# A change to a kernel

A Trainium2 kernel in raw Bass. Each change is traced through the code before it is run; then its result is given, and at the end why.

## The inputs

The reference program's inputs, by name, type and shape:

~~~text
L0_attn_x: float32 [8, 1024, 512]
L0_attn_W_qk: float32 [512, 1024]
L0_attn_b_qk: float32 [1024]
L0_attn_W_v: float32 [512, 512]
L0_attn_b_v: float32 [512]
L0_attn_W_out: float32 [512, 512]
L0_attn_b_out: float32 [512]
L0_attn_ln_gamma: float32 [512]
L0_attn_ln_beta: float32 [512]
L0_ffn_W_r: float32 [512, 512]
L0_ffn_W_k: float32 [512, 512]
L0_ffn_W_v: float32 [512, 512]
L0_ffn_mu_r: float32 [512]
L0_ffn_mu_k: float32 [512]
~~~

## The kernel

This version passes the check below. Parts that the changes do not touch are left out, as marked.

~~~python
from contextlib import ExitStack
import concourse.bass as bass
from concourse import mybir
F32 = mybir.dt.float32
F32R = mybir.dt.float32r
ALU = mybir.AluOpType
ACT = mybir.ActivationFunctionType
AX_X = mybir.AxisListType.X
P = 128
B, T, C = 8, 1024, 512
HEADS, DH = 8, 64
KC = C // P
TT = T // P
HALF = T // 2
V_ROWS = [1, 4, 7, 10]
XHATS = 4
EPS = 1e-5
RSQRT2 = 2.0 ** -0.5
SCALE = DH ** -0.5
def f32(ap):
# ... lines 21 to 30 stand in the diff
            return ctx.enter_context(nc.sbuf_tensor(name, shape, dt))
        def sem(name):
            return ctx.enter_context(nc.semaphore(name))
        wqk_hi = sb("wqk_hi", [P, KC, HEADS, 2, DH], F32R)
        wqk_lo = sb("wqk_lo", [P, KC, HEADS, 2, DH], F32R)
        wv_hi = sb("wv_hi", [P, KC, C], F32R)
        wv_lo = sb("wv_lo", [P, KC, C], F32R)
        bqk = sb("bqk", [P, HEADS])
        bv = sb("bv", [P, C])
        xT_hi = sb("xT_hi", [P, KC, T], F32R)
        xT_lo = sb("xT_lo", [P, KC, T], F32R)
        qA = [sb(f"qA{i}", [P, T], F32R) for i in range(2)]
        kA = [sb(f"kA{i}", [P, T], F32R) for i in range(2)]
        qB = [sb(f"qB{i}", [DH + 1, T], F32R) for i in range(2)]
        kB = [sb(f"kB{i}", [DH + 1, T], F32R) for i in range(2)]
        v = sb("v", [P, TT, C])
        probs = sb("probs", [P, TT, T])
        acc = sb("acc", [P, T])
        half_max = sb("half_max", [P, TT, 2])
        neg_max = sb("neg_max", [P, TT])
        max_row = sb("max_row", [TT, P], F32R)
        ones = sb("ones", [P, DH])
        sums_sq = sb("sums_sq", [32, 32])
        inv_sq = sb("inv_sq", [32, 32])
        inv_cols = sb("inv_cols", [P, HALF])
        sums = inv_cols
        oT = [sb(f"oT{i}", [P, HALF]) for i in range(2)]
        xb = stage[:, :, :, :].rearrange("p a k n -> p (a k) n")
        xhat = [sb(f"xhat{i}", [P, C]) for i in range(XHATS)]
        bn6 = sb("bn6", [P, TT, 6])
        mean_var = sb("mean_var", [P, TT, 2])
        rstd = sb("rstd", [P, TT])
        neg_half = sb("neg_half", [P, TT])
        eps = sb("eps", [P, TT])
        raw_area = probs[:, :, :].rearrange("p a b -> p (a b)")
# ... lines 66 to 76 stand in the diff
            return ps_misc[:, :]
        wqk_in = [sem(f"wqk_in{i}") for i in range(KC)]
        wv_in = sem("wv_in")
        b_in = sem("b_in")
        pass2_in = sem("pass2_in")
        bqk_done = sem("bqk_done")
        wq_scaled = sem("wq_scaled")
        wq_hi_done = sem("wq_hi_done")
        wq_lo_done = sem("wq_lo_done")
        wk_hi_done = sem("wk_hi_done")
        wk_lo_done = sem("wk_lo_done")
        wv_hi_done = sem("wv_hi_done")
        wv_lo_done = sem("wv_lo_done")
        x_in = [sem(f"x_in{i}") for i in range(4)]
        bn_done = sem("bn_done")
# ... lines 92 to 97 left out
        xT_hi_done = sem("xT_hi_done")
        xT_lo_done = sem("xT_lo_done")
        qk_done = sem("qk_done")
        qk_hi_done = sem("qk_hi_done")
        q_dup_in = [sem(f"q_dup_in{i}") for i in range(2)]
        k_dup_in = [sem(f"k_dup_in{i}") for i in range(2)]
        k_lo_done = sem("k_lo_done")
# ... lines 105 to 107 left out
        rows_done = sem("rows_done")
        max_done = sem("max_done")
        neg_max_done = sem("neg_max_done")
        max_turned = sem("max_turned")
        max_row_done = sem("max_row_done")
# ... lines 113 to 115 left out
        acc_done = sem("acc_done")
        sum_done = sem("sum_done")
        pv_done = sem("pv_done")
        sum_copied = sem("sum_copied")
        sums_in = sem("sums_in")
        recip_done = sem("recip_done")
        inv_out = sem("inv_out")
        inv_in = sem("inv_in")
        o_copied = sem("o_copied")
        o_done = sem("o_done")
        o_last = sem("o_last")
        oT_free = [sem(f"oT_free{i}") for i in range(2)]
        ident_set = sem("ident_set")
        ones_set = sem("ones_set")
# ... lines 130 to 137 stand in the diff
            @block.sync
            def _(sp):
                def load_x(b, i):
                    sp.dma_start(xb[:, 2 * i:2 * i + 2, :], x_tiles[b][:, 2 * i:2 * i + 2, :]).then_inc(x_in[i], 16)
                for i in range(4):
                    load_x(0, i)
                wqk_view = w_qk.rearrange("(k p) (h d s) -> k p h d s", p=P, h=HEADS, s=2)
                for kc in range(KC):
                    sp.dma_start(wqk_raw[:, kc], wqk_view[kc]).then_inc(wqk_in[kc], 16)
                bqk_view = b_qk.rearrange("(h d s) -> s d h", h=HEADS, s=2)
                for s in range(2):
                    sp.dma_start(bqk[s * DH:(s + 1) * DH, :], bqk_view[s], allow_slow_non_contiguous=True).then_inc(b_in, 16)
                sp.dma_start(wv_raw, w_v.rearrange("(k p) n -> p k n", p=P)).then_inc(wv_in, 16)
                sp.dma_start(bv[:, :], b_v.rearrange("(o n) -> o n", o=1).broadcast_to([P, C])).then_inc(b_in, 16)
                sp.dma_start(w_out_raw[:, :, :], w_out.rearrange("(k p) n -> p k n", p=P)).then_inc(pass2_in, 16)
                def copy_qk(b, h, half):
                    sp.wait_ge(qk_hi_done, 16 * b + 2 * h + half + 1)
                    cols = slice(half * HALF, (half + 1) * HALF)
                    i = h % 2
                    sp.dma_start(f32(qA[i][DH:P, cols]), f32(qA[i][0:DH, cols])).then_inc(q_dup_in[half], 16)
                    sp.dma_start(f32(kB[i][0:DH, cols]), f32(kA[i][DH:P, cols])).then_inc(k_dup_in[half], 16)
                def place_max_row(b, h):
                    sp.wait_ge(max_row_done, 8 * b + h + 1)
                    sp.dma_start(f32(qB[h % 2][DH:DH + 1, :]).rearrange("o (r n) -> o r n", r=TT),
                                 f32(max_row[:, :])).then_inc(max_row_in, 16)
                def square_sums(b, h):
                    sp.wait_ge(sum_copied, 8 * b + h + 1)
                    for half in range(2):
                        sp.dma_start(sums_sq[16 * half:16 * half + 16, :],
                                     sums[DH * half:DH * half + 1, :].rearrange("o (r n) -> o r n", r=16)).then_inc(sums_in, 16)
                def spread_inv(b, h):
                    sp.wait_ge(recip_done, 8 * b + h + 1)
                    sp.dma_start(inv_scratch[h % 2].rearrange("a (r n) -> (a r) n", r=16), inv_sq[:, :]).then_inc(inv_out, 16)
                    sp.wait_ge(inv_out, 128 * b + 16 * h + 16)
                    for half in range(2):
                        sp.dma_start(inv_cols[DH * half:DH * half + DH, :],
                                     inv_scratch[h % 2][half:half + 1, :].broadcast_to([DH, HALF])).then_inc(inv_in, 16)
                def store_o(b, h):
                    sp.wait_ge(o_done, 8 * b + h + 1)
                    for half in range(2):
                        sp.dma_start(o_scratch[b][half, h, :, :],
                                     oT[h % 2][half * DH:(half + 1) * DH, :]).then_inc(oT_free[h % 2], 16)
# ... lines 180 to 212 left out
                for half in range(2):
                    sp.dma_start(o_scratch[B - 1][half, HEADS - 1, :, :],
                                 oT[1][half * DH:(half + 1) * DH, :]).then_inc(oT_free[1], 16)
# ... lines 216 to 219 left out
            def _(pool):
                pool.memset(ident[:, :], 0.0).then_inc(ident_set, 1)
                pool.wait_ge(ident_set, 1)
                pool.affine_select(out=ident[:, :], in_=ident[:, :], compare_op=ALU.not_equal, fill=1.0, base=0,
# ... lines 224 to 257 left out
                def head(b, h, last):
# ... lines 259 to 262 left out
                    for j in range(1, TT):
# ... lines 264 to 273 left out
            def _(dve):
                dve.memset(ones[:, :], 1.0).then_inc(ones_set, 1)
                for i in range(2):
                    dve.memset(f32(kB[i][DH:DH + 1, :]), 1.0).then_inc(ones_set, 1)
# ... lines 278 to 281 left out
                def aggregate():
                    for t in range(TT):
                        ins = dve.bn_aggr(mean_var[:, t, :], bn6[:, t, :])
                    ins.then_inc(bn_done, 1)
                def keep_stats(b):
                    dve.wait_ge(rstd_done, b + 1)
                    dve.tensor_copy(ln1_stats[:, bass.ds(b * TT, TT), 0], mean_var[:, :, 0])
                    dve.tensor_copy(ln1_stats[:, bass.ds(b * TT, TT), 1], rstd[:, :]).then_inc(stats_kept, 1)
                def normalise(b, t):
                    if t >= XHATS:
                        dve.wait_ge(xhatT_done, 8 * b + t - XHATS + 1)
                    dve.tensor_scalar(xhat[t % XHATS][:, :], xb[:, t, :], mean_var[:, t, 0:1], rstd[:, t:t + 1],
                                      ALU.subtract, ALU.mult).then_inc(xhat_done, 1)
                def store_xT_lo(b, t, turned):
                    dve.wait_ge(xT_hi_done, 8 * b + t + 1)
                    cols = slice(t * P, (t + 1) * P)
                    dve.tensor_tensor(xT_lo[:, :, cols], turned, f32(xT_hi[:, :, cols]),
                                      ALU.subtract).then_inc(xT_lo_done, 1)
                def store_qk_lo(b, h, half, ps=ps_misc):
                    dve.wait_ge(qk_hi_done, 16 * b + 2 * h + half + 1)
                    cols = slice(half * HALF, (half + 1) * HALF)
                    i, hd = h % 2, h % HEADS
                    dve.scalar_tensor_tensor(kA[i][0:DH, cols], ps[DH:P, :], bqk[DH:P, hd:hd + 1],
                                             f32(kA[i][DH:P, cols]), ALU.add, ALU.subtract).then_inc(k_lo_done, 1)
                    dve.scalar_tensor_tensor(qB[i][0:DH, cols], ps[0:DH, :], bqk[0:DH, hd:hd + 1],
                                             f32(qA[i][0:DH, cols]), ALU.add, ALU.subtract).then_inc(q_lo_done, 1)
                def store_v(b, t):
# ... lines 309 to 321 stand in the diff
                    dve.reciprocal(inv_sq[:, :], sums_sq[:, :]).then_inc(recip_done, 1)
                for t in range(TT):
                    stats(0, t)
                dve.wait_ge(bn_step, TT)
                aggregate()
                keep_stats(0)
                for t in range(TT):
                    normalise(0, t)
                    if t >= 2:
                        store_xT_lo(0, t - 2, first_turns[(t - 2) % 4])
                dve.wait_ge(b_in, 48)
                dve.tensor_scalar(bqk[0:DH, :], bqk[0:DH, :], SCALE, None, ALU.mult).then_inc(bqk_done, 1)
                for t in (TT - 2, TT - 1):
                    store_xT_lo(0, t, first_turns[t % 4])
# ... lines 336 to 344 stand in the diff
                    extra = not last
                    if extra and place == 5:
                        dve.wait_ge(bn_step, 8 * b + 16)
                    store_qk_lo(b, h + 1, 0)
                    if extra and 2 <= place <= 4:
                        for t in range(3 * place - 6, min(3 * place - 3, TT)):
# ... lines 351 to 385 stand in the diff
                    for t in range(2):
                        store_xT_lo(b + 1, t, turn_bank(t))
                    store_qk_lo(b, h + 1, 1)
                    for t in range(2, 4):
# ... lines 390 to 405 stand in the diff
                    for t in range(6, 8):
                        store_xT_lo(b + 1, t, turn_bank(t))
# ... lines 408 to 422 stand in the diff
                    if place == 0:
                        late_v_head(b, h)
                    elif place == 6 and not last:
                        turning_head(b, h)
                    elif place == 7 and not last:
                        early_v_head(b, h)
                    elif place == 7:
                        invert_sums(b, h - 1)
                    else:
                        plain_head(b, h, last)
                head(0, 0, False)
                head(0, 1, False)
                with dve.Fori(0, B - 1) as b:
                    for h in range(2, HEADS + 2):
                        head(b, h, False)
# ... lines 438 to 444 stand in the diff
            @block.scalar
            def _(act):
                def split_wqk(kc):
                    act.wait_ge(wqk_in[kc], 16)
                    act.activation(wqk_hi[:, kc, :, 1, :], wqk_raw[:, kc, :, :, 1], ACT.Copy).then_inc(wk_hi_done, 1)
                    act.activation(wqk_raw[:, kc, :, :, 0], wqk_raw[:, kc, :, :, 0], ACT.Copy,
                                   scale=SCALE).then_inc(wq_scaled, 1)
                    act.wait_ge(wq_scaled, kc + 1)
                    act.activation(wqk_hi[:, kc, :, 0, :], wqk_raw[:, kc, :, :, 0], ACT.Copy).then_inc(wq_hi_done, 1)
                def store_xT_hi(b, t, turned):
                    act.wait_ge(xhatT_done, 8 * b + t + 1)
                    act.activation(xT_hi[:, :, t * P:(t + 1) * P], turned, ACT.Copy).then_inc(xT_hi_done, 1)
                def store_qk_hi(b, h, half, ps=ps_misc):
                    act.wait_ge(qk_done, 16 * b + 2 * h + half + 1)
                    cols = slice(half * HALF, (half + 1) * HALF)
                    i, hd = h % 2, h % HEADS
                    act.activation(kA[i][DH:P, cols], ps[DH:P, :], ACT.Identity, bias=bqk[DH:P, hd:hd + 1])
                    act.activation(qA[i][0:DH, cols], ps[0:DH, :], ACT.Identity,
# ... lines 463 to 474 stand in the diff
                def exponent(b, h, first, end):
                    for j in range(first, end):
                        act.wait_ge(scores_done, 64 * b + 8 * h + j + 1)
                        if h >= 1:
                            act.wait_ge(acc_done, 56 * b + 7 * h - 7 + max(j, 1))
                        act.activation(probs[:, j, :], ps_st[j % 2][:, :], ACT.Exp).then_inc(exp_done, 1)
                for kc in range(KC - 1):
                    split_wqk(kc)
                for t in range(TT):
                    store_xT_hi(0, t, first_turns[t % 4])
                    if t == 1:
                        split_wqk(KC - 1)
                act.wait_ge(wv_in, 16)
                act.activation(wv_hi[:, :, :], wv_raw, ACT.Copy).then_inc(wv_hi_done, 1)
                act.wait_ge(bqk_done, 1)
                for half in range(2):
                    store_qk_hi(0, 0, half, (ps_misc, ps_o)[half])
                act.wait_ge(wq_lo_done, KC)
                act.wait_ge(wv_lo_done, 1)
                def plain_head(b, h, more):
# ... lines 495 to 501 left out
                    exponent(b, h, 0, TT)
                def turning_head(b, h):
# ... lines 504 to 516 left out
                    exponent(b, h, 4, TT)
                def early_v_head(b, h):
# ... lines 519 to 525 left out
                    exponent(b, h, 1, TT)
# ... lines 527 to 542 left out
            def _(pe):
                def turn_xhat(b, t, turned, bufs=XHATS):
                    pe.wait_ge(xhat_done, 8 * b + t + 1)
                    for k in range(KC):
                        ins = pe.transpose(turned[:, k, :], xhat[t % XHATS][:, k * P:(k + 1) * P], ident[:, :])
                    ins.then_inc(xhatT_done, 1)
                def project_qk(b, h, half, first, end, ps=ps_misc):
                    cols = slice(half * HALF, (half + 1) * HALF)
                    prods = [(w, xt, kc) for kc in range(KC) for w, xt in ((wqk_lo, xT_hi), (wqk_hi, xT_lo), (wqk_hi, xT_hi))]
                    for n in range(first, end):
                        w, xt, kc = prods[n]
                        ins = pe.matmul(ps[:, :], w[:, kc, h % HEADS, :, :].rearrange("p s d -> p (s d)"), xt[:, kc, cols],
                                        start=(n == 0), stop=(n == 11))
                    if end == 12:
                        ins.then_inc(qk_done, 1)
                def project_v(b, t):
                    prods = [(xt, w, kc) for kc in range(KC) for xt, w in ((xT_lo, wv_hi), (xT_hi, wv_lo), (xT_hi, wv_hi))]
                    for i, (xt, w, kc) in enumerate(prods):
                        ins = pe.matmul(v_bank(b, t), xt[:, kc, t * P:(t + 1) * P], w[:, kc, :], start=(i == 0), stop=(i == 11))
                    ins.then_inc(v_done, 1)
                def free_of_qk(b, h, half):
                    pe.wait_ge(q_lo_done, 16 * b + 2 * h + half + 1)
                def free_of_xhat(b, t):
                    pe.wait_ge(xT_hi_done, 8 * b + t + 1)
# ... lines 567 to 593 stand in the diff
                            pe.wait_ge(q_lo_done, 16 * b + 2 * h + 2)
                            for half in range(2):
                                pe.wait_ge(k_dup_in[half], 128 * b + 16 * h + 16)
                            pe.wait_ge(max_row_in, 128 * b + 16 * h + 16)
                        if h >= 1 or j >= 2:
                            pe.wait_ge(exp_done, 64 * b + 8 * h + j - 1)
                        tile = slice(j * P, (j + 1) * P)
                        for half in range(2):
                            cols = slice(half * HALF, (half + 1) * HALF)
                            pe.matmul(ps_st[j % 2][:, cols], kA[h % 2][:, tile], qA[h % 2][:, cols], start=True, stop=False)
                            ins = pe.matmul(ps_st[j % 2][:, cols], kB[h % 2][:, tile], qB[h % 2][:, cols], start=False, stop=True)
                        ins.then_inc(scores_done, 1)
                def p_at_v(b, h, first_tile):
                    hd = h % HEADS
                    if first_tile == 0 and h >= 1:
                        pe.wait_ge(o_copied, 8 * b + h)
                    for j in range(first_tile, first_tile + 4):
                        pe.wait_ge(exp_done, 64 * b + 8 * h + j + 1)
                        for half in range(2):
                            ins = pe.matmul(ps_o[half * DH:(half + 1) * DH, :], v[:, j, hd * DH:(hd + 1) * DH],
                                            probs[:, j, half * HALF:(half + 1) * HALF], start=(j == 0), stop=(j == TT - 1))
                    if first_tile == 4:
                        ins.then_inc(pv_done, 1)
                def sum_rows(b, h, all_max):
# ... lines 618 to 624 stand in the diff
                for t in range(TT):
                    if t >= 4:
                        free_of_xhat(0, t - 4)
                    turn_xhat(0, t, first_turns[t % 4])
                free_of_xhat(0, TT - 1)
                pe.wait_ge(wk_lo_done, KC)
                pe.wait_ge(wq_lo_done, KC)
                for half in range(2):
                    project_qk(0, 0, half, 0, 12, (ps_misc, ps_o)[half])
# ... lines 634 to 645 stand in the diff
                        sum_rows(b, h - 1, 8 * b + h + 1)
                    turn_max(b, h)
                def plain_head(b, h, last):
# ... lines 649 to 723 stand in the diff
                    project_qk(b, h + 1, 1, 0, 4)
                    pe.wait_ge(max_row_done, 8 * b + h + 1)
                    turn_xhat(b + 1, 0, turn_bank(0))
                    project_qk(b, h + 1, 1, 4, 8)
                    pe.wait_ge(sum_copied, 8 * b + h)
                    turn_xhat(b + 1, 1, turn_bank(1))
                    project_qk(b, h + 1, 1, 8, 12)
                    free_of_xhat(b + 1, 0)
                    turn_xhat(b + 1, 2, turn_bank(2))
                    scores(b, h, 0, 1)
                    free_of_xhat(b + 1, 1)
# ... lines 735 to 802 stand in the diff
                    p_at_v(b, h, 0)
                    scores(b, h, 6, 8)
                    p_at_v(b, h, 4)
                    pe.wait_ge(sum_copied, 8 * b + h)
                    sum_rows(b, h, 8 * b + h + 1)
                def head(b, h, last):
                    place = h % HEADS
                    if place == 0:
                        late_v_head(b, h)
                    elif place == 6 and not last:
                        turning_head(b, h)
                    elif place == 7 and not last:
                        early_v_head(b, h)
                    elif place == 7:
# ... lines 817 to 826 left out
def mix_pass(nc, x, o_scratch, w_out_raw, stage, b_out, gamma, beta, w_k, w_v, mu_r, mu_k, out, ln1_stats, ident):
    with ExitStack() as ctx:
        def sb(name, shape, dt=F32):
            return ctx.enter_context(nc.sbuf_tensor(name, shape, dt))
        def sem(name):
            return ctx.enter_context(nc.semaphore(name))
# ... lines 833 to 868 left out
        bank = [ctx.enter_context(nc.psum_tensor(f"bank{i}", [P, C], F32)) for i in range(8)]
        ps_y, ps_k, ps_r, ps_v = bank[0:2], bank[2:4], bank[4:6], bank[6:8]
        ps_turn = ps_y + ps_r
        WEIGHT_TURNS = [(0, 2), (2, 4), (4, 6), (6, 12)]
        def weight_bank(u):
            return bank[2 + u % 6][:, :]
# ... lines 875 to 929 left out
        with nc.Block() as block:
            @block.sync
            def _(sp):
# ... lines 933 to 946 left out
                def step(g, par, first, second):
                    if first and not (isinstance(g, int) and g == CHUNKS - 1):
# ... lines 949 to 959 left out
            def _(pool):
# ... lines 961 to 964 left out
                def step(g, par, first, second):
                    if first:
# ... lines 967 to 984 left out
            def _(dve):
# ... lines 986 to 1007 left out
                def aggregate(mv, done):
                    for t in range(NT):
                        ins = dve.bn_aggr(mv[:, t, :], bn6[:, t, :])
                    ins.then_inc(done, 1)
# ... lines 1012 to 1049 left out
                def step(g, par, first, second):
                    f = g - 1
                    if first:
# ... lines 1053 to 1060 left out
                    if second:
                        if not first:
                            mix_lo(f, "r")
                        activation_lo(f, 0)
                    if first:
# ... lines 1066 to 1071 left out
                    if first:
                        dve.wait_ge(rstd_y_done, g + 1)
                    for t in range(NT):
                        if first:
# ... lines 1076 to 1081 left out
                    more = first and not (isinstance(g, int) and g == CHUNKS - 1)
                    if first:
# ... lines 1084 to 1086 left out
                    if first:
# ... lines 1088 to 1103 left out
                    if first:
# ... lines 1105 to 1107 left out
                    if first:
# ... lines 1109 to 1111 left out
                    if first:
# ... lines 1113 to 1117 left out
            def _(act):
                def weight_hi(u):
                    n, kc = ("r", "k", "v")[u // KC], u % KC
                    act.wait_ge(w_turned, u + 1)
                    act.activation(hi[n][:, kc, :], weight_bank(u), ACT.Copy).then_inc(w_hi_done, 1)
                def split_o(g):
                    if not (isinstance(g, int) and g == 0):
                        act.wait_ge(o_in, 16 * g)
                    act.activation(o_hi[:, :, :], o_raw[:, :, :], ACT.Copy).then_inc(o_hi_done, 1)
                def mix_before(g, n, kc):
                    act.activation(mixed[:, kc, :], lnT[:, kc, 0:CHUNK], ACT.Copy,
                                   scale=mu1[n][:, kc:kc + 1]).then_inc(before_done[n], 1)
                def mix_hi(g, n, kc):
                    act.wait_ge(mixed_done[n], 4 * g + kc + 1)
                    act.activation(m_hi[n][:, kc, :], mixed[:, kc, :], ACT.Copy).then_inc(m_hi_done[n], 1)
                act.activation(hi["out"][:, :, :], raw["out"], ACT.Copy).then_inc(wo_split, 1)
                split_o(0)
                def step(g, par, first, second):
# ... lines 1136 to 1139 left out
                    if first:
# ... lines 1141 to 1154 left out
                    if first and not (isinstance(g, int) and g == CHUNKS - 1):
# ... lines 1156 to 1162 left out
                    if first:
                        for t in range(NT):
# ... lines 1165 to 1167 left out
                            act.activation(lnT[:, :, 1 + t * P:1 + (t + 1) * P],
                                           ps_turn[t][:, :].rearrange("p (k n) -> p k n", k=KC),
                                           ACT.Copy).then_inc(lnT_done, 1)
# ... lines 1171 to 1182 left out
            def _(pe):
                def turn_weight(u):
# ... lines 1185 to 1189 left out
                    for d in range(KC):
                        ins = pe.transpose(weight_bank(u)[:, d * P:(d + 1) * P], raw[n][:, d, kc * P:(kc + 1) * P],
                                           ident[:, :])
                    ins.then_inc(w_turned, 1)
                def product(out, a_hi, a_lo, b_hi, b_lo, a_cols, b_cols, done):
                    prods = [(a, b, kc) for kc in range(KC) for a, b in ((a_lo, b_hi), (a_hi, b_lo), (a_hi, b_hi))]
                    for i, (a, b, kc) in enumerate(prods):
                        ins = pe.matmul(out, a[:, kc, a_cols], b[:, kc, b_cols], start=(i == 0), stop=(i == len(prods) - 1))
                    ins.then_inc(done, 1)
                whole = slice(0, C)
                def value_product(f, t):
                    if t >= 2:
                        pe.wait_ge(rkv_done, 4 * f + t - 1)
                    product(ps_v[t % 2][:, :], act_hi, act_lo, hi["v"], lo["v"], slice(t * P, (t + 1) * P), whole, kv_done)
                def step(g, par, first, second):
# ... lines 1205 to 1207 left out
                    if first:
                        pe.wait_ge(o_hi_done, g + 1)
                        pe.wait_ge(o_lo_done, g + 1)
                        for t in range(NT):
# ... lines 1212 to 1215 left out
                            product(ps_y[t % 2][:, :], o_hi, o_lo, hi["out"], lo["out"], slice(t * P, (t + 1) * P), whole, y_done)
# ... lines 1217 to 1219 left out
                    if second:
                        pe.wait_ge(m_hi_done["k"], 4 * f + 4)
                        pe.wait_ge(m_lo_done["k"], 4 * f + 4)
                        for d in range(KC):
                            if d >= 2:
                                pe.wait_ge(relu_done, 4 * f + d - 1)
                            product(ps_k[d % 2][:, :], hi["k"], lo["k"], m_hi["k"], m_lo["k"], slice(d * P, (d + 1) * P), whole, k_done)
                        pe.wait_ge(m_hi_done["r"], 4 * f + 4)
                        pe.wait_ge(m_lo_done["r"], 4 * f + 4)
                        for t in range(NT):
                            if t >= 2:
                                pe.wait_ge(gate_done, 4 * f + t - 1)
                            product(ps_r[t % 2][:, :], m_hi["r"], m_lo["r"], hi["r"], lo["r"], slice(t * P, (t + 1) * P), whole, r_done)
                        pe.wait_ge(act_lo_done, 4 * f + 4)
                        value_product(f, 0)
                    if first:
                        for t in range(NT):
# ... lines 1237 to 1243 left out
                            for k in range(KC):
                                ins = pe.transpose(ps_turn[t][:, k * P:(k + 1) * P], y[:, t, k * P:(k + 1) * P], ident[:, :])
                            ins.then_inc(ln2_turned, 1)
# ... lines 1247 to 1252 left out
def seq_preln_block(nc, x, w_qk, b_qk, w_v, b_v, w_out, b_out, gamma, beta, w_r, w_k, w_v2, mu_r, mu_k, out):
    with ExitStack() as ctx:
        ident = ctx.enter_context(nc.sbuf_tensor("ident", [P, P], F32))
        ln1_stats = ctx.enter_context(nc.sbuf_tensor("ln1_stats", [P, B * TT, 2], F32))
        stage = ctx.enter_context(nc.sbuf_tensor("stage", [P, 2, KC, C], F32))
        w_out_raw = ctx.enter_context(nc.sbuf_tensor("w_out_raw", [P, KC, C], F32))
        o_scratch = nc.dram_tensor("o_scratch", [B, 2, HEADS, DH, HALF], F32, kind="Internal").ap()
        inv_scratch = nc.dram_tensor("inv_scratch", [2, 2, HALF], F32, kind="Internal").ap()
        attention_pass(nc, x, w_qk, b_qk, w_v, b_v, w_out, w_r, w_out_raw, stage, o_scratch, inv_scratch, ln1_stats, ident)
        mix_pass(nc, x, o_scratch, w_out_raw, stage, b_out, gamma, beta, w_k, w_v2, mu_r, mu_k, out, ln1_stats, ident)
# ... lines 1263 to 1279 left out
~~~

## The check

Each version is built for the chip and then run in the instruction-level simulator with its race detector on. The run must end, and the outputs must be finite and agree with the reference within bounds. A version can fail by a data race, a semaphore race, a deadlock, NaN or inf, wrong values, a read of memory that it has not written, or a refusal by the build. The simulator fills memory that was never written with NaN and refuses most reads of bytes that still belong to an earlier tile.

## Change 1, to the kernel above

~~~diff
--- before.py
+++ after.py
@@ -21,10 +21,10 @@
     return ap.bitcast(F32)
 def chunks_of(o_scratch):
     return o_scratch.rearrange("b c h d t -> (b c) (h d) t").rearrange("g (k p) t -> g p k t", p=P)
-def rows_of(j):
-    if j < 8:
-        return j % 4, j // 4
-    return 4 + (j - 8) // 2, j % 2
+def rows_of(m):
+    if m < 4:
+        return 2 * (m % 2), m // 2
+    return 4 + 2 * ((m - 4) // 2), m % 2
 def attention_pass(nc, x, w_qk, b_qk, w_v, b_v, w_out, w_r, w_out_raw, stage, o_scratch, inv_scratch, ln1_stats, ident):
     with ExitStack() as ctx:
         def sb(name, shape, dt=F32):
@@ -66,11 +66,12 @@
         wqk_raw = raw_area[:, 0:KC * 2 * C].rearrange("p (k h d s) -> p k h d s", k=KC, h=HEADS, s=2)
         wv_raw = raw_area[:, KC * 2 * C:KC * 3 * C].rearrange("p (k n) -> p k n", k=KC)
         ps_st = [ctx.enter_context(nc.psum_tensor(f"ps_st{i}", [P, T], F32)) for i in range(2)]
-        ps_max = [ctx.enter_context(nc.psum_tensor(f"ps_max{i}", [P, HALF], F32)) for i in range(2)]
+        ps_pair = ctx.enter_context(nc.psum_tensor("ps_pair", [P, 2, HALF], F32))
+        ps_max = [ps_pair[:, i, :] for i in range(2)]
         ps_o = ctx.enter_context(nc.psum_tensor("ps_o", [P, HALF], F32))
         ps_misc = ctx.enter_context(nc.psum_tensor("ps_misc", [P, HALF], F32))
         misc4 = ps_misc[:, :].rearrange("p (k n) -> p k n", k=KC)
-        first_turns = [misc4] + [ps[:, :].rearrange("p (k n) -> p k n", k=KC) for ps in (ps_max[0], ps_max[1], ps_o)]
+        first_turns = [misc4] + [ps.rearrange("p (k n) -> p k n", k=KC) for ps in (ps_max[0], ps_max[1], ps_o[:, :])]
         def v_bank(b, t):
             if isinstance(b, int) and b == 0 and t < 4:
                 return ps_st[t // 2][:, t % 2 * HALF:(t % 2 + 1) * HALF]
@@ -130,8 +131,8 @@
         stats_kept = sem("stats_kept")
         x_tiles = x.rearrange("b (t p) c -> b p t c", p=P)
         def turn_bank(t):
-            bank = ps_misc if t in (4, 5, 6) else ps_max[1] if t in (1, 3) else ps_max[0]
-            return bank[:, :].rearrange("p (k n) -> p k n", k=KC)
+            bank = ps_misc[:, :] if t in (4, 5, 6) else ps_max[1] if t in (1, 3) else ps_max[0]
+            return bank.rearrange("p (k n) -> p k n", k=KC)
         def has_next(b, h, ahead, last):
             return not (last and h + ahead >= HEADS)
         with nc.Block() as block:
@@ -309,13 +310,12 @@
                     dve.wait_ge(v_done, 8 * b + t + 1)
                     dve.tensor_tensor(v[:, t, :], v_bank(b, t), bv[:, :], ALU.add).then_inc(v_stored, 1)
                 def reduce_max(b, h, first, end):
-                    for j in range(first, end):
-                        r, kh = rows_of(j)
-                        dve.wait_ge(rows_done, 128 * b + 16 * h + j + 1)
-                        dve.tensor_reduce(half_max[:, r, kh:kh + 1], ps_max[(j + 1) % 2][:, :], AX_X,
-                                          ALU.max).then_inc(max_done, 1)
+                    for m in range(first, end):
+                        r, kh = rows_of(m)
+                        dve.wait_ge(rows_done, 64 * b + 8 * h + m + 1)
+                        dve.tensor_reduce(half_max[:, r:r + 2, kh], ps_pair[:, :, :], AX_X, ALU.max).then_inc(max_done, 1)
                 def join_max(b, h):
-                    dve.wait_ge(max_done, 128 * b + 16 * h + 16)
+                    dve.wait_ge(max_done, 64 * b + 8 * h + 8)
                     dve.tensor_reduce(neg_max[:, :], half_max[:, :, :], AX_X, ALU.max, negate=True).then_inc(neg_max_done, 1)
                 def invert_sums(b, h):
                     dve.wait_ge(sums_in, 256 * b + 32 * h + 32)
@@ -336,9 +336,9 @@
                 for half in range(2):
                     store_qk_lo(0, 0, half, (ps_misc, ps_o)[half])
                 for t in range(4):
-                    reduce_max(0, 0, 3 * t, 3 * t + 3)
+                    reduce_max(0, 0, t, t + 1)
                     store_v(0, t)
-                reduce_max(0, 0, 12, 16)
+                reduce_max(0, 0, 4, 8)
                 join_max(0, 0)
                 def plain_head(b, h, last):
                     place = h % HEADS
@@ -351,35 +351,33 @@
                             stats(b + 1, t)
                     if extra and place == 5:
                         aggregate()
-                    reduce_max(b, h + 1, 0, 3)
+                    reduce_max(b, h + 1, 0, 2)
                     store_qk_lo(b, h + 1, 1)
-                    reduce_max(b, h + 1, 3, 4)
                     if h >= 1:
                         invert_sums(b, h - 1)
-                    reduce_max(b, h + 1, 4, 10)
+                    reduce_max(b, h + 1, 2, 5)
                     if extra and place == 5:
                         keep_stats(b + 1)
                         for t in range(4):
                             normalise(b + 1, t)
-                    reduce_max(b, h + 1, 10, 16)
+                    reduce_max(b, h + 1, 5, 8)
                     join_max(b, h + 1)
                 def late_v_head(b, h):
                     bb = b + h // HEADS
                     store_qk_lo(b, h + 1, 0)
-                    reduce_max(b, h + 1, 0, 3)
+                    reduce_max(b, h + 1, 0, 2)
                     store_qk_lo(b, h + 1, 1)
-                    reduce_max(b, h + 1, 3, 4)
                     if h >= 1:
                         invert_sums(b, h - 1)
-                    reduce_max(b, h + 1, 4, 7)
+                    reduce_max(b, h + 1, 2, 4)
                     store_v(bb, 4)
-                    reduce_max(b, h + 1, 7, 9)
+                    reduce_max(b, h + 1, 4, 5)
                     store_v(bb, 5)
-                    reduce_max(b, h + 1, 9, 10)
+                    reduce_max(b, h + 1, 5, 6)
                     store_v(bb, 6)
-                    reduce_max(b, h + 1, 10, 12)
+                    reduce_max(b, h + 1, 6, 7)
                     store_v(bb, 7)
-                    reduce_max(b, h + 1, 12, 16)
+                    reduce_max(b, h + 1, 7, 8)
                     join_max(b, h + 1)
                 def turning_head(b, h):
                     store_qk_lo(b, h + 1, 0)
@@ -390,16 +388,15 @@
                         store_xT_lo(b + 1, t, turn_bank(t))
                     normalise(b + 1, 4)
                     normalise(b + 1, 5)
-                    reduce_max(b, h + 1, 0, 2)
+                    reduce_max(b, h + 1, 0, 1)
                     store_xT_lo(b + 1, 4, turn_bank(4))
-                    reduce_max(b, h + 1, 2, 4)
+                    reduce_max(b, h + 1, 1, 2)
                     invert_sums(b, h - 1)
-                    reduce_max(b, h + 1, 4, 5)
                     store_xT_lo(b + 1, 5, turn_bank(5))
-                    reduce_max(b, h + 1, 5, 7)
+                    reduce_max(b, h + 1, 2, 3)
                     normalise(b + 1, 6)
                     normalise(b + 1, 7)
-                    reduce_max(b, h + 1, 7, 16)
+                    reduce_max(b, h + 1, 3, 8)
                     join_max(b, h + 1)
                 def early_v_head(b, h):
                     store_qk_lo(b, h + 1, 0)
@@ -408,15 +405,15 @@
                     reduce_max(b, h + 1, 0, 1)
                     invert_sums(b, h - 1)
                     store_qk_lo(b, h + 1, 1)
-                    reduce_max(b, h + 1, 1, 7)
+                    reduce_max(b, h + 1, 1, 4)
                     store_v(b + 1, 0)
-                    reduce_max(b, h + 1, 7, 9)
+                    reduce_max(b, h + 1, 4, 5)
                     store_v(b + 1, 1)
-                    reduce_max(b, h + 1, 9, 11)
+                    reduce_max(b, h + 1, 5, 6)
                     store_v(b + 1, 2)
-                    reduce_max(b, h + 1, 11, 13)
+                    reduce_max(b, h + 1, 6, 7)
                     store_v(b + 1, 3)
-                    reduce_max(b, h + 1, 13, 16)
+                    reduce_max(b, h + 1, 7, 8)
                     join_max(b, h + 1)
                 def head(b, h, last):
                     place = h % HEADS
@@ -438,7 +435,7 @@
                 for h in range(2, HEADS):
                     head(B - 1, h, True)
                 dve.wait_ge(sum_done, 8 * B)
-                dve.reciprocal(xhat[0][:, :], ps_max[1][:, :]).then_inc(recip_done, 1)
+                dve.reciprocal(xhat[0][:, :], ps_max[1]).then_inc(recip_done, 1)
                 dve.wait_ge(recip_done, 8 * B)
                 dve.wait_ge(oT_free[1], 16 + 128 * B - 32)
                 dve.tensor_tensor(oT[1][:, :], ps_o[:, :], xhat[0][:, :], ALU.mult).then_inc(o_last, 1)
@@ -463,12 +460,12 @@
                                    bias=bqk[0:DH, hd:hd + 1]).then_inc(qk_hi_done, 1)
                 def store_max_row(b, h):
                     act.wait_ge(max_turned, 8 * b + h + 1)
-                    act.activation(max_row[:, :], ps_max[0][0:TT, 0:P], ACT.Copy).then_inc(max_row_done, 1)
+                    act.activation(max_row[:, :], ps_pair[0:TT, 0, 0:P], ACT.Copy).then_inc(max_row_done, 1)
                 def store_o(b, h):
                     act.wait_ge(sum_done, 8 * b + h + 1)
                     if h >= 1:
                         act.wait_ge(o_done, 8 * b + h)
-                    act.activation(sums[:, :], ps_max[1][:, :], ACT.Copy).then_inc(sum_copied, 1)
+                    act.activation(sums[:, :], ps_max[1], ACT.Copy).then_inc(sum_copied, 1)
                     act.wait_ge(pv_done, 8 * b + h + 1)
                     act.wait_ge(oT_free[h % 2], 128 * b + 16 + 32 * (h // 2))
                     act.activation(oT[h % 2][:, :], ps_o[:, :], ACT.Copy).then_inc(o_copied, 1)
@@ -567,27 +564,29 @@
                     pe.wait_ge(xT_lo_done, 8 * b + t + 1)
                 def free_of_v(b, t):
                     pe.wait_ge(v_stored, 8 * b + t + 1)
-                def rows(b, h, first, end):
-                    for j in range(first, end):
-                        r, kh = rows_of(j)
-                        if j == 0:
-                            pe.wait_ge(q_dup_in[0], 128 * b + 16 * h + 16)
-                            pe.wait_ge(k_lo_done, 16 * b + 2 * h + 1)
-                            if h >= 2:
-                                pe.wait_ge(sum_copied, 8 * b + h - 1)
-                        if j == 1 and h >= 1:
+                def rows(b, h, m):
+                    r, kh = rows_of(m)
+                    if m == 0:
+                        pe.wait_ge(q_dup_in[0], 128 * b + 16 * h + 16)
+                        pe.wait_ge(k_dup_in[0], 128 * b + 16 * h + 16)
+                        if h >= 2:
+                            pe.wait_ge(sum_copied, 8 * b + h - 1)
+                        if h >= 1:
                             pe.wait_ge(max_row_done, 8 * b + h)
-                        if j == 4:
-                            pe.wait_ge(k_lo_done, 16 * b + 2 * h + 2)
-                        if j == 8:
-                            pe.wait_ge(q_dup_in[1], 128 * b + 16 * h + 16)
-                        if j >= 2:
-                            pe.wait_ge(max_done, 128 * b + 16 * h + j - 1)
-                        pe.matmul(ps_max[(j + 1) % 2][:, :], qA[h % 2][:, r * P:(r + 1) * P],
-                                  kA[h % 2][:, kh * HALF:(kh + 1) * HALF], start=True, stop=True).then_inc(rows_done, 1)
+                    if m == 2:
+                        pe.wait_ge(k_dup_in[1], 128 * b + 16 * h + 16)
+                    if m == 4:
+                        pe.wait_ge(q_dup_in[1], 128 * b + 16 * h + 16)
+                    if m >= 1:
+                        pe.wait_ge(max_done, 64 * b + 8 * h + m)
+                    cols = slice(kh * HALF, (kh + 1) * HALF)
+                    pe.matmul(ps_pair[:, 0, :], qA[h % 2][0:DH, r * P:(r + 1) * P], kB[h % 2][0:DH, cols],
+                              start=True, stop=True)
+                    pe.matmul(ps_pair[:, 1, :], qA[h % 2][DH:P, (r + 1) * P:(r + 2) * P], kA[h % 2][DH:P, cols],
+                              start=True, stop=True).then_inc(rows_done, 1)
                 def turn_max(b, h):
                     pe.wait_ge(neg_max_done, 8 * b + h + 1)
-                    pe.transpose(ps_max[0][0:TT, 0:P], neg_max[:, :], ident[:, :]).then_inc(max_turned, 1)
+                    pe.transpose(ps_pair[0:TT, 0, 0:P], neg_max[:, :], ident[:, :]).then_inc(max_turned, 1)
                 def scores(b, h, first, end):
                     for j in range(first, end):
                         if j == 0:
@@ -618,7 +617,7 @@
                     pe.wait_ge(neg_max_done, all_max)
                     pe.wait_ge(acc_done, 56 * b + 7 * h + 7)
                     for half in range(2):
-                        ins = pe.matmul(ps_max[1][half * DH:(half + 1) * DH, :], ones[:, :],
+                        ins = pe.matmul(ps_pair[half * DH:(half + 1) * DH, 1, :], ones[:, :],
                                         acc[:, half * HALF:(half + 1) * HALF], start=True, stop=True)
                     ins.then_inc(sum_done, 1)
                 pe.wait_ge(ident_set, 2)
@@ -634,12 +633,15 @@
                 pe.wait_ge(wv_lo_done, 1)
                 pe.wait_ge(ones_set, 3)
                 for t in range(4):
-                    rows(0, 0, 3 * t, 3 * t + 3)
+                    rows(0, 0, t)
                     project_v(0, t)
-                rows(0, 0, 12, 14)
+                rows(0, 0, 4)
                 free_of_qk(0, 0, 0)
-                project_qk(0, 1, 0, 0, 12)
-                rows(0, 0, 14, 16)
+                project_qk(0, 1, 0, 0, 6)
+                rows(0, 0, 5)
+                project_qk(0, 1, 0, 6, 12)
+                rows(0, 0, 6)
+                rows(0, 0, 7)
                 def begin_head(b, h):
                     if h >= 1:
                         p_at_v(b, h - 1, 4)
@@ -649,75 +651,67 @@
                     begin_head(b, h)
                     free_of_qk(b, h + 1, 0)
                     project_qk(b, h + 1, 1, 0, 4)
-                    rows(b, h + 1, 0, 1)
+                    rows(b, h + 1, 0)
                     project_qk(b, h + 1, 1, 4, 8)
-                    rows(b, h + 1, 1, 2)
                     project_qk(b, h + 1, 1, 8, 12)
-                    rows(b, h + 1, 2, 3)
+                    rows(b, h + 1, 1)
                     scores(b, h, 0, 1)
-                    rows(b, h + 1, 3, 4)
                     scores(b, h, 1, 3)
-                    rows(b, h + 1, 4, 6)
+                    rows(b, h + 1, 2)
                     scores(b, h, 3, 4)
-                    rows(b, h + 1, 6, 8)
+                    rows(b, h + 1, 3)
                     more = not (last and h == HEADS - 2)
                     if more:
                         free_of_qk(b, h + 1, 1)
                         project_qk(b, h + 2, 0, 0, 4)
                     scores(b, h, 4, 5)
-                    rows(b, h + 1, 8, 10)
+                    rows(b, h + 1, 4)
                     scores(b, h, 5, 6)
                     p_at_v(b, h, 0)
-                    rows(b, h + 1, 10, 12)
+                    rows(b, h + 1, 5)
                     scores(b, h, 6, 7)
-                    rows(b, h + 1, 12, 13)
+                    rows(b, h + 1, 6)
                     if more:
                         project_qk(b, h + 2, 0, 4, 8)
-                    rows(b, h + 1, 13, 14)
                     scores(b, h, 7, 8)
-                    rows(b, h + 1, 14, 15)
                     if more:
                         project_qk(b, h + 2, 0, 8, 12)
-                    rows(b, h + 1, 15, 16)
+                    rows(b, h + 1, 7)
                 def late_v_head(b, h):
                     bb = b + h // HEADS
                     begin_head(b, h)
                     free_of_qk(b, h + 1, 0)
                     project_qk(b, h + 1, 1, 0, 4)
-                    rows(b, h + 1, 0, 1)
+                    rows(b, h + 1, 0)
                     project_qk(b, h + 1, 1, 4, 8)
-                    rows(b, h + 1, 1, 2)
                     project_qk(b, h + 1, 1, 8, 12)
-                    rows(b, h + 1, 2, 3)
+                    rows(b, h + 1, 1)
                     if h == 0:
                         free_of_v(0, 3)
                     scores(b, h, 0, 1)
-                    rows(b, h + 1, 3, 4)
                     scores(b, h, 1, 3)
-                    rows(b, h + 1, 4, 6)
+                    rows(b, h + 1, 2)
                     scores(b, h, 3, 4)
-                    rows(b, h + 1, 6, 7)
+                    rows(b, h + 1, 3)
                     free_of_qk(b, h + 1, 1)
                     project_v(bb, 4)
                     scores(b, h, 4, 5)
-                    rows(b, h + 1, 7, 9)
+                    rows(b, h + 1, 4)
                     free_of_v(bb, 4)
                     project_v(bb, 5)
                     scores(b, h, 5, 6)
-                    rows(b, h + 1, 9, 10)
                     p_at_v(b, h, 0)
                     free_of_v(bb, 5)
                     project_v(bb, 6)
-                    rows(b, h + 1, 10, 12)
+                    rows(b, h + 1, 5)
                     scores(b, h, 6, 7)
                     free_of_v(bb, 6)
                     project_v(bb, 7)
-                    rows(b, h + 1, 12, 14)
+                    rows(b, h + 1, 6)
                     scores(b, h, 7, 8)
-                    rows(b, h + 1, 14, 15)
+                    rows(b, h + 1, 7)
                     free_of_v(bb, 7)
                     project_qk(b, h + 2, 0, 0, 12)
-                    rows(b, h + 1, 15, 16)
                 def turning_head(b, h):
                     begin_head(b, h)
                     free_of_qk(b, h + 1, 0)
@@ -735,68 +729,63 @@
                     turn_xhat(b + 1, 3, turn_bank(3))
                     scores(b, h, 1, 3)
                     free_of_xhat(b + 1, 3)
-                    rows(b, h + 1, 0, 2)
+                    rows(b, h + 1, 0)
                     free_of_qk(b, h + 1, 1)
                     turn_xhat(b + 1, 4, turn_bank(4))
                     scores(b, h, 3, 4)
-                    rows(b, h + 1, 2, 4)
+                    rows(b, h + 1, 1)
                     scores(b, h, 4, 5)
-                    rows(b, h + 1, 4, 5)
                     free_of_xhat(b + 1, 4)
                     turn_xhat(b + 1, 5, turn_bank(5))
-                    rows(b, h + 1, 5, 6)
+                    rows(b, h + 1, 2)
                     scores(b, h, 5, 6)
-                    rows(b, h + 1, 6, 7)
+                    rows(b, h + 1, 3)
                     p_at_v(b, h, 0)
-                    rows(b, h + 1, 7, 9)
+                    rows(b, h + 1, 4)
                     scores(b, h, 6, 7)
-                    rows(b, h + 1, 9, 11)
+                    rows(b, h + 1, 5)
                     free_of_xhat(b + 1, 5)
                     project_qk(b, h + 2, 0, 0, 4)
-                    rows(b, h + 1, 11, 12)
                     scores(b, h, 7, 8)
-                    rows(b, h + 1, 12, 13)
+                    rows(b, h + 1, 6)
                     project_qk(b, h + 2, 0, 4, 8)
-                    rows(b, h + 1, 13, 14)
                     project_qk(b, h + 2, 0, 8, 12)
-                    rows(b, h + 1, 14, 16)
+                    rows(b, h + 1, 7)
                 def early_v_head(b, h):
                     begin_head(b, h)
                     free_of_qk(b, h + 1, 0)
                     turn_xhat(b + 1, 6, turn_bank(6))
                     pe.wait_ge(max_row_done, 8 * b + h + 1)
                     turn_xhat(b + 1, 7, turn_bank(7))
-                    rows(b, h + 1, 0, 1)
                     scores(b, h, 0, 1)
                     free_of_xhat(b + 1, 7)
+                    rows(b, h + 1, 0)
                     project_qk(b, h + 1, 1, 0, 12)
                     scores(b, h, 1, 2)
-                    rows(b, h + 1, 1, 3)
+                    rows(b, h + 1, 1)
                     scores(b, h, 2, 3)
-                    rows(b, h + 1, 3, 5)
+                    rows(b, h + 1, 2)
                     scores(b, h, 3, 4)
-                    rows(b, h + 1, 5, 6)
                     scores(b, h, 4, 5)
-                    rows(b, h + 1, 6, 7)
+                    rows(b, h + 1, 3)
                     p_at_v(b, h, 0)
                     free_of_qk(b, h + 1, 1)
                     project_v(b + 1, 0)
-                    rows(b, h + 1, 7, 9)
+                    rows(b, h + 1, 4)
                     scores(b, h, 5, 6)
                     free_of_v(b + 1, 0)
                     project_v(b + 1, 1)
-                    rows(b, h + 1, 9, 11)
+                    rows(b, h + 1, 5)
                     scores(b, h, 6, 7)
                     free_of_v(b + 1, 1)
                     project_v(b + 1, 2)
-                    rows(b, h + 1, 11, 13)
+                    rows(b, h + 1, 6)
                     scores(b, h, 7, 8)
                     free_of_v(b + 1, 2)
                     project_v(b + 1, 3)
-                    rows(b, h + 1, 13, 15)
+                    rows(b, h + 1, 7)
                     free_of_v(b + 1, 3)
                     project_qk(b, h + 2, 0, 0, 12)
-                    rows(b, h + 1, 15, 16)
                 def final_head(b, h):
                     begin_head(b, h)
                     scores(b, h, 0, 6)
~~~

### Trace

1. The hunks in order:
 - `rows_of` now maps 8 steps `m` instead of 16.
 - `ps_max` becomes two views of `ps_pair` [P, 2, HALF], and `first_turns` and `turn_bank` follow it.
 - DVE: `reduce_max` covers two row tiles per step, `join_max` has a new count, and the reduce ranges change in the prologue and the four head kinds. The final reciprocal reads `ps_max[1]`.
 - ACT: `store_max_row` and `store_o` read the new views.
 - PE: `rows` issues two K=64 matmuls. `k_dup_in` waits come in and `k_lo_done` waits go. `turn_max`, `sum_rows`, the prologue and the heads are re-placed.

2. PSUM space and banks. `ps_st` takes 2 x 4096 bytes, `ps_pair` 4096, `ps_o` and `ps_misc` 2048 each: 16384 bytes, all 8 banks, as before. `ps_pair` begins at 8192 in declaration order, so each `[:, i, :]` is one 2 KiB bank. Each matmul writes 512 fp32 with `start=True`, within one zero region.

3. Coverage of `half_max`. m=0..3 gives (0,0), (2,0), (0,1), (2,1). m=4..7 gives (4,0), (4,1), (6,0), (6,1). With `r:r+2`, all 8 x 2 entries are written once per head. The reduce takes [P,2,512] along X into [P,2] at stride 2, and plane 0 holds tile r while plane 1 holds r+1, matching the `rows` matmuls. The join reads all 16, so none is stale.

4. Operands of the pair. Does each half hold the same k? `copy_qk` writes `kB[0:DH]` from `kA[DH:P]`, which is k_hi, and `qA[DH:P]` from `qA[0:DH]`, q_hi. Both matmuls therefore form q_hi·k_hi. Stationary and moving operands both start at partition 0, then both at 64. The Trainium skill allows such row tiles (TensorE) but forbids two row tiles in one bank at once (PSUM page); here they are in separate banks. All four are F32R tensors that `scores` already feeds to matmuls.

5. Values. The old product was q_hi·(k_lo+k_hi), the new one q_hi·k_hi. The maximum only shifts the exponent. The same shift enters every key of a row through `qB[DH]` against the ones in `kB[DH]`, and the sum divides it out. The shift differs from the true maximum only by a rounding-size amount, so neither overflow nor a wrong ratio follows.

6. Are the inputs ready? m=0 waits `q_dup_in[0]` and `k_dup_in[0]` at 128b+16h+16. Each semaphore gets one DMA of 16 per head, 128 per batch, so the counts fit. Those DMAs start after `qk_hi_done`, carried by the `qA` activation, the second of the two ACT writes; ACT is strict FIFO, and the DMA itself relies on it for `kA[DH:P]`. m=2 (kh=1) waits `k_dup_in[1]`, and m=4 (r=4, column 512) waits `q_dup_in[1]`. Every column is covered before use.

7. Removed `k_lo_done` waits. Who still orders `kA[0:DH]` before `scores`? `rows` no longer reads those partitions. `scores` at j=0 waits `q_lo_done` 16b+2h+2, and DVE issues the k_lo instruction before q_lo for each half. DVE is strict FIFO, so the count covers k_lo. Releasing `ps_misc` after a q/k projection likewise rests on `free_of_qk`, still present before each such reuse.

8. Handshake counts. PE before step m waits `max_done` 64b+8h+m. For h=0: m=1 needs 1, m=7 needs 7. DVE waits `rows_done` m+1, and join waits 8. For h=9 in the loop, m=3 waits 64b+75, which is 72 earlier reductions plus 3. `rows_done` sits on the second matmul; matmuls complete in order, so the first has landed.

9. Both banks are now written at m=0. Is bank 0 still holding the turned maximum, or bank 1 the sums? In `head` h the call is `rows(b, h+1, 0)`. It waits `max_row_done` 8b+h+1 (ACT has read bank 0) and, for h+1 >= 2, `sum_copied` 8b+h (bank 1 read). At h=0 no sums precede. Earlier reductions are covered by `turn_max` waiting `neg_max_done`. In the other direction, `sum_rows` and `turn_max` wait the join before writing either bank.

10. Turns in the banks. `turning_head` puts t=0,2 in bank 0 and t=1,3 in bank 1; `free_of_xhat(b + 1, 3)` precedes m=0, and its count also covers t=2. `early_v_head` puts t=7 in bank 0, and m=0 has moved behind `free_of_xhat(b + 1, 7)`. In the prologue `free_of_xhat(0, TT - 1)` stands before any `rows`.

11. Overwrites of `kB[0:DH]`, newly read by `rows`. Head h+2 reuses the buffer through `copy_qk`, after ACT, after `qk_done`. That last projection part comes after `scores(b, h, 7, 8)` in every non-final head kind, hence after all readers of head h in PE order. It also keeps a later `k_dup_in` increment from meeting the new wait.

12. Can the waits lock? Plain head: PE m=0, m=1 (max_done 1), scores 0..2, m=2. DVE: reduce 0,1, `store_qk_lo(b, h + 1, 1)`, `invert_sums`, reduce 2..4. PE m=1 comes after the complete half-1 projection, so DVE never needs a later PE step. `max_row_done` moved ahead of projection part 4:8, but the old place was already before 8:12, where `qk_done` is raised, and `max_turned` precedes both.

13. Late-v: PE m=3, v4, m=4, v5, v6, m=5, v7, m=6, m=7; DVE reduce 2,3, v4, 4, v5, 5, v6, 6, v7, 7. v6 needs only `v_stored` of v5, and m=5 needs reduce 4. v7 needs v6, after reduce 5. It proceeds. Early-v: after m=4 DVE stores v1, then reduces 5, and PE alternates alike. Turning: turn 5 precedes m=2, and DVE handles xT_lo 5 before reduce 2.

14. SP order is left out. In early-v, scores 0 now precedes m=0, while DVE inverts after reduce 0; a lock would need `place_max_row` behind `spread_inv`. The old plain head had scores 0 before j=3 and the inversion after it, so there SP puts the max row first. Nor does a printed line make `copy_qk` half 1 depend on later scores.

15. Weighing: sums, counts, banks and buffers close. The riskiest new access is m=0 writing both banks together, closed by the joined `max_row_done` and `sum_copied` waits. The remaining doubt is the unprinted SP and ACT order around the earlier `k_dup_in[1]` wait. The forecast is a pass.

Verdict before the run: it passes the check (chance of passing: 83 in 100).

### Result

The version passed the check. It also gave the right result on a Trainium2 chip.

## Why change 1 passed

A near version failed with a data race:

~~~text
PsumBankConflict: PSUM bank conflict (core 0): PE WRITE(ps_pair) and the earlier DVE READ(ps_pair) both use PSUM bank 4, partitions 0-31, and nothing orders them: the earlier instruction is DVE instruction #194 and engine PE is only synchronized with DVE instructions through #192.
Prior Instruction I-1720 : DVE TensorTensor wait:S[xT_hi_done]>=R[DVE_tmp_1717] out=[dt.float32r@xT_lo_set+896:[[4096, 128], [1024, 4], [1, 128]]] in=[dt.float32@ps_pair_set:[[1024, 128], [1, 512]], dt.float32@xT_hi_set+896:[[4096, 128], [1024, 4], [1, 128]]] op=AluOpType.subtract  update:S[xT_lo_done]++1
[cut]
~~~

From that version to this one:

~~~diff
--- before.py
+++ after.py
@@ -758,7 +758,7 @@
                     pe.wait_ge(max_row_done, 8 * b + h + 1)
                     turn_xhat(b + 1, 7, turn_bank(7))
-                    rows(b, h + 1, 0)
                     scores(b, h, 0, 1)
                     free_of_xhat(b + 1, 7)
+                    rows(b, h + 1, 0)
                     project_qk(b, h + 1, 1, 0, 12)
                     scores(b, h, 1, 2)
~~~

The change makes the first `rows` step write both banks of `ps_pair`; the old first step wrote only `ps_max[1]`. In `early_v_head`, `turn_xhat(b + 1, 7, turn_bank(7))` has just filled `ps_max[0]`, which ACT and DVE must still read. The line that keeps this right is `free_of_xhat(b + 1, 7)`, now ahead of `rows(b, h + 1, 0)`. It waits for `xT_hi_done` and `xT_lo_done` to reach tile 7's count. The waits inside `rows` do not cover this: `max_row_done` was met before tile 7 was turned, and `sum_copied`, raised by ACT, does not cover DVE's read of `ps_max[0]`.

The near version had `rows(b, h + 1, 0)` before that wait. Its message names DVE #194, a subtract that writes `xT_lo_set+896`, which is column 7 x 128, and reads `ps_pair_set` over `[1, 512]` from its start, the first bank. PE was synchronized with DVE only through #192. The PE instruction is not identified beyond its write to `ps_pair`; it is likely the `ps_pair[:, 0, :]` matmul of m=0. The deciding rule comes from the message: two engines may not use one PSUM bank and partitions unordered. The Trainium skill's PSUM page agrees and describes a hardware collision error. The near version on a chip: not run.

The trace in hindsight. The forecast was right. Step 10 decided it: it puts tile 7 in bank 0 and sees m=0 "moved behind `free_of_xhat(b + 1, 7)`", the very line the near version lacked in that place. Step 15 is false where it says m=0 writing both banks is "closed by the joined `max_row_done` and `sum_copied` waits". In `early_v_head` the `max_row_done` wait is met before turn 7 refills bank 0, so `free_of_xhat(b + 1, 7)` closes that access. Step 2's place for `ps_pair`, byte 8192, is bank 4, as the message has it. Step 14 rested on left-out SP lines and inferred their order from the old head; the passing run settles that doubt, and the unprinted order before the `k_dup_in[1]` wait, as no deadlock.

To carry over. When a change makes one PE step write two PSUM banks where it wrote one, check at every call site that the last readers of each bank, on ACT and on DVE, are waited for before that step. A wait met before the bank was refilled does not count.
